# A change to a kernel

A Trainium2 kernel in raw Bass. Each change is traced through the code before it is run; then its result is given, and at the end why.

## The inputs

From the reference program:

~~~python
kernel_name = 'mk_seq_postln_d2_jaxref_r8_3b80ca'
~~~

The reference program's inputs, by name, type and shape:

~~~text
L0_attn_x: float32 [1, 1024, 256]
L0_attn_z: float32 [4, 256, 256]
L0_attn_W_bc: float32 [128, 256]
L0_attn_W_dt: float32 [256, 64]
L0_attn_b_dt: float32 [256]
L0_attn_A_log: float32 [256, 32]
L0_attn_D_param: float32 [256]
L0_ffn_wq_gate: int32 [704, 256]
L0_ffn_s_gate: float32 [704]
L0_ffn_wq_up: int32 [704, 256]
L0_ffn_s_up: float32 [704]
L0_ffn_wq_down: int32 [256, 704]
L0_ffn_s_down: float32 [256]
L1_attn_W_in_states: float32 [512, 256]
L1_attn_W_in_gates: float32 [512, 256]
L1_attn_conv_w: float32 [512, 4]
L1_attn_conv_b: float32 [512]
L1_attn_W_dt: float32 [128, 512]
L1_attn_W_b: float32 [16, 512]
L1_attn_W_c: float32 [16, 512]
L1_attn_W_dtproj: float32 [512, 128]
L1_attn_b_dtproj: float32 [512]
L1_attn_A_log: float32 [512, 16]
L1_attn_D: float32 [512]
L1_attn_W_out: float32 [256, 512]
L1_ffn_ln1_w: float32 [256]
L1_ffn_ln2_w: float32 [256]
L1_ffn_wq: float32 [256, 2048]
L1_ffn_wk: float32 [256, 2048]
L1_ffn_wv: float32 [256, 2048]
L1_ffn_wo: float32 [2048, 256]
L1_ffn_gate_w: float32 [16, 256]
L1_ffn_eg_w: float32 [16, 176, 256]
L1_ffn_eu_w: float32 [16, 176, 256]
L1_ffn_ed_w: float32 [16, 256, 176]
L1_ffn_sg_w: float32 [352, 256]
L1_ffn_su_w: float32 [352, 256]
L1_ffn_sd_w: float32 [256, 352]
~~~

## The kernel

This version passes the check below. Parts that the changes do not touch are left out, as marked.

~~~python
from collections import deque
from contextlib import ExitStack
from dataclasses import dataclass
from functools import partial
import numpy as np
import concourse.bass as bass
from concourse import mybir
ALU = mybir.AluOpType
ACT = mybir.ActivationFunctionType
AX = mybir.AxisListType
F32 = mybir.dt.float32
BF16 = mybir.dt.bfloat16
I32 = mybir.dt.int32
P = 128
TOKENS, DIM = 1024, 256
SIZES = (256, 256, 256, 256)
CHUNKS, LAST = len(SIZES), len(SIZES) - 1
START = [sum(SIZES[:c]) for c in range(CHUNKS)]
T, TB = max(SIZES), max(SIZES) // P
KD = DIM // P
# ... lines 21 to 23 left out
FT = -(-HIDDEN0 // P)
ZERO_POINT = 128.0
INNER1, STATE1, TAPS = 512, 16, 4
K1 = INNER1 // P
HALVES1 = K1 // 2
PAIR = 2
HEADS, HEAD = 16, 128
EXPERTS, TOPK, EXPERT_I, SHARED_I = 16, 6, 176, 352
MT = EXPERTS * EXPERT_I // P
# ... lines 33 to 36 left out
PARTS = 3
UNITS = (STATE0, STATE1 * HALVES1)
STATES = (STATE0, STATE1)
SCAN_BANKS, DRIVES, SLOTS, ROWS, PROBS = 3, 3, 3, 5, 4
WO_GROUP = 4
GROUPS = [list(range(i, min(i + 2, MT + ST))) for i in range(MT, MT + ST, 2)]
GROUPS += [list(range(i, min(i + 2, MT))) for i in range(0, MT, 2)]
N_GROUPS = len(GROUPS)
SHARED_GROUPS = -(-ST // 2)
# ... lines 46 to 48 left out
LENT = 2
# ... lines 50 to 52 left out
def last_in(slot):
    return GROUP_OF[max(range(slot, len(FETCHES), DEPTH))]
# ... lines 55 to 72 left out
SCORED = [(c, h, qb) for c in range(CHUNKS) for h in range(HEADS) for qb in range(blocks(c))]
PRODUCTS = [(c, h, j) for c in range(CHUNKS) for h in range(HEADS) for j in range(key_groups(c))]
class Signal:
    def __init__(self, sem, per, step=1):
        self.sem, self.per, self.step = sem, per, step
    def at(self, c, i=-1):
        return (c * self.per + (i if i >= 0 else self.per + i) + 1) * self.step
class Order:
    def __init__(self, sem):
        self.sem, self.count = sem, 0
# ... lines 83 to 88 left out
    def wait_ge(self, signal, c, i=-1):
        self.wait_value(signal.sem, signal.at(c, i))
# ... lines 91 to 93 left out
            self.engine.wait_ge(sem, value)
class Idle:
# ... lines 96 to 102 stand in the diff
    fetch_head = rms_square = rms_mean = rms_scale = rms_turn = residual = place = make_v = make_qk = nothing
    score = invert = turn = apply = even_out = turn_out = project_out = nothing
    fetch_expert = store = route = route_rank = route_pick = turn_weights = up_gate = up = weigh_up = down = nothing
    finish_sum = finish = nothing
# ... lines 107 to 109 left out
class Stage:
    run: partial
    parts: tuple
    after: tuple = ()
    gives: tuple = ()
    bank: tuple = ()
    among: tuple = WORK
    until: tuple = ()
    lag: float = 0.2
    user: tuple = ()
    holder: tuple = ()
# ... lines 121 to 131 left out
DMA = "sp", 0.3
TABLE = 1.3
class Lane:
    def __init__(self, stages, bonus=0.0, window=12):
        self.stages, self.bonus, self.window = stages, bonus, window
        self.queue, self.over = deque(), False
    def candidates(self):
        while len(self.queue) < self.window and not self.over:
            stage = next(self.stages, "over")
            if stage == "over":
                self.over = True
            elif stage is None:
                break
            else:
                self.queue.append([stage, 0, 0.0])
        blocked = set()
        for entry in self.queue:
            stage, i, _ = entry
            if stage.parts[i][0] not in blocked:
                yield entry
            blocked.update(engine for engine, _ in stage.parts[i:])
    def emitted(self, entry, over):
        entry[1] += 1
        entry[2] = over
        if entry[1] == len(entry[0].parts):
            self.queue.remove(entry)
class Units:
    def __init__(self, p, reached):
        self.p, self.reached, self.order, self.next = p, reached, [], [(0, 0), (0, 0)]
    def lanes(self):
        return [Lane(self.fetches(), 1.0, 1), Lane(self.decays(), 0.9), Lane(self.drives()), Lane(self.scans()),
                Lane(self.weighs(), 0.15), Lane(self.carries(), 1.0), Lane(self.adds()), Lane(self.skips(), 0.5)]
# ... lines 164 to 249 left out
    def adds(self):
        for unit in self.each():
# ... lines 252 to 259 left out
                            ("y", 0, layer + half))
            elif c == 0:
# ... lines 262 to 269 stand in the diff
    def skips(self):
        for unit in self.each():
# ... lines 272 to 279 left out
class Chain:
    def __init__(self, p):
        self.p = p
    def lanes(self):
        return [Lane(self.first(), 1.0, 8), Lane(self.second(), 1.5, 16)]
    def softplus(self, c, g, given, use):
        p, size, layer = self.p, SIZES[c], min(g, 1)
        yield Stage(partial(p.softplus_abs, c, g), (act(size, size),), (given,), (("abs", c, g),),
                    user=("softplus", c, g))
        yield Stage(partial(p.softplus_x, c, g), (dve(size, size),), (("abs", c, g),),
# ... lines 290 to 303 stand in the diff
                        until=("read", "dt", c))
            yield from self.softplus(c, 0, ("dt", c), ("dt", c))
    def normalize(self, c, j):
# ... lines 307 to 310 left out
        after = (("out", c - 2),) if j == 2 and c > 1 else ()
# ... lines 312 to 321 left out
        size, n = SIZES[c], blocks(c)
# ... lines 323 to 339 left out
        for kt in range(K1 + 1):
# ... lines 341 to 355 left out
    def behind(self, c):
        p = self.p
        size, n = SIZES[c], blocks(c)
# ... lines 359 to 362 left out
        yield Stage(partial(p.to_tokens, c, 2), (pe_turn(2 * n),), (("s2", c),),
                    (("tok", c, 2), ("scratch", "y", c)), ("tok", c, 2), until=("normed", c, 2))
        yield from self.normalize(c, 2)
    def second(self):
# ... lines 367 to 375 stand in the diff
    def lanes(self):
        return [Lane(self.into_heads(), 0.4, 8), Lane(self.projections(), 0.4, 8), Lane(self.scores(), 0.5, 6),
                Lane(self.products(), 0.6, 8), Lane(self.results(), 0.7, 8), Lane(self.experts(), 0.3, 2),
                Lane(self.routing(), 0.8, 8), Lane(self.hidden(), 0.5, 6), Lane(self.weighed(), 0.6, 4),
                Lane(self.sums(), 0.7, 6)]
    def rms(self, c, r, given):
        p, size, n = self.p, SIZES[c], blocks(c)
# ... lines 383 to 386 left out
        free = ()
        if c:
            free = (("raised", c - 1, N_GROUPS - 1),) if r else (("qk_mm", c - 1, HEADS - 1), ("v_mm", c - 1, HEADS - 1))
        yield Stage(partial(p.rms_turn, c, r), (pe_turn(2 * n), act(size + 90, size + 90)),
                    (("scaled", c, r), *free), (("hT", c, r), ("hn", c, r)), ("rms", c, r))
    def into_heads(self):
        p = self.p
        for c in range(CHUNKS):
            for h in range(HEADS):
# ... lines 396 to 402 stand in the diff
                if c:
                    yield Stage(partial(p.place, c, h), (DMA,), self.kv_free(c, h), (("past", c, h),), lag=4.0)
    def kv_free(self, c, h):
        bc, bh = divmod(c * HEADS + h - 3, HEADS)
        free = (("av", bc, bh),) if bc >= 0 else ()
# ... lines 408 to 410 left out
    def past(self, c, h):
        return (("past", c, h),) if c else ()
    def projections(self):
        p = self.p
        for c in range(CHUNKS):
            size, n = SIZES[c], blocks(c)
            for h in range(HEADS):
# ... lines 418 to 420 left out
                bc, bh = divmod(c * HEADS + h - 2, HEADS)
                if bc >= 0:
                    given += (("scored", bc, bh),)
                yield Stage(partial(p.make_qk, c, h), (pe(*[size] * 4), act(size, size)), given,
                            (("qk", c, h), ("qk_mm", c, h)), ("qk", c, h))
    def scores(self):
# ... lines 427 to 433 stand in the diff
            if bc >= 0:
                after += (("evened", bc, bh),)
# ... lines 436 to 439 left out
    def products(self):
        p = self.p
        def turn(i):
# ... lines 443 to 445 left out
            after = (("probs", c, h, blocks(c) - 1),)
# ... lines 447 to 460 left out
        for i, (c, h, j) in enumerate(PRODUCTS):
            first = c and (h, j) == (0, 0)
# ... lines 463 to 468 left out
    def results(self):
        p = self.p
        for c in range(CHUNKS):
            n, size = blocks(c), SIZES[c]
            for h in range(HEADS):
                yield Stage(partial(p.invert, c, h), (dve(2),), (("probs", c, h, n - 1),), (("inverse", c, h),))
                bc, bh = divmod(c * HEADS + h - 2, HEADS)
                free = (("aoT", bc, bh),) if bc >= 0 else ()
                yield Stage(partial(p.even_out, c, h), (act(*[HEAD + 100] * n),),
                            (("av", c, h), ("inverse", c, h), *free), (("evened", c, h),))
                bc, bh = divmod(c * HEADS + h - 4, HEADS)
                free = (("x4", bc, bh // WO_GROUP),) if bc >= 0 else ()
                yield Stage(partial(p.turn_out, c, h), (pe_turn(n), act(size)), (("evened", c, h), *free),
                            (("aoT", c, h),), ("out", c, h))
                if h % WO_GROUP == WO_GROUP - 1:
# ... lines 484 to 490 stand in the diff
            for n in range(len(FETCHES)):
                i = n % DEPTH
# ... lines 493 to 499 stand in the diff
                    after = (("qk_mm", c, HEADS - 4 + LENT), ("v_mm", c, HEADS - 4 + LENT))
                yield Stage(partial(p.fetch_expert, c, n), (DMA,), after, (("expert", c, n),), lag=4.5)
# ... lines 502 to 514 left out
    def hidden(self):
        p = self.p
        for c in range(CHUNKS):
            for g, tiles in enumerate(GROUPS):
                width = len(tiles) * SIZES[c]
                free = (("down", c, g - 3),) if g >= 3 else ()
# ... lines 521 to 532 left out
    def sums(self):
        p = self.p
        for c in range(CHUNKS):
            n = blocks(c)
            for g, tiles in enumerate(GROUPS):
                done = "raised" if g < SHARED_GROUPS else "weighted"
                yield Stage(partial(p.down, c, g), (pe(*[DIM] * len(tiles) * n),), ((done, c, g),),
                            (("down", c, g),), ("acc", c) if g == 0 else (), until=("moe", c) if g == 0 else ())
            yield Stage(partial(p.finish_sum, c), (("dve", 1.0 + 0.85 * n), POOL_POWER),
# ... lines 542 to 554 stand in the diff
    while True:
        best = None
        for lane in lanes:
            for entry in lane.candidates():
                stage, i, ready = entry
                engine, us = stage.parts[i]
# ... lines 561 to 586 left out
        engine, us = stage.parts[i]
# ... lines 588 to 641 left out
def build_program(nc, d, out):
    ctx = ExitStack()
    with ctx:
        def sb(name, shape, dt=F32):
            return ctx.enter_context(nc.sbuf_tensor(name, shape, dt))
        def many(name, n, shape, dt=F32):
            return [sb(f"{name}{i}", shape, dt) for i in range(n)]
        def semaphore(name):
            return ctx.enter_context(nc.semaphore(name))
        def signal(name, per, step=1):
            return Signal(semaphore(name), per, step)
# ... lines 653 to 664 left out
        ident_b = sb("ident_b", [P, P], BF16)
        mask_b = sb("mask_b", [P, P], BF16)
        earlier = sb("earlier", [P, EXPERTS * EXPERTS], BF16)
        spread_b = sb("spread_b", [PARTS * EXPERTS, MT * P], BF16)
# ... lines 669 to 671 left out
        d0_plus1 = sb("d0_plus1", [P, KD])
# ... lines 673 to 677 left out
        wq_gate = sb("wq_gate", [P, KD, HIDDEN0], I32)
        wq_up = sb("wq_up", [P, KD, HIDDEN0], I32)
        wq_down = sb("wq_down", [P, FT, DIM], I32)
        w_in1 = sb("w_in1", [P, KD, 2 * INNER1])
        w_x1 = sb("w_x1", [P, K1, P + 2 * STATE1])
        w_dtproj = sb("w_dtproj", [P, INNER1])
        w_out1 = sb("w_out1", [P, K1, DIM])
        w_router = sb("w_router", [P, KD, EXPERTS])
        w_gate0, w_up0, w_down0 = (w[:, :, :].bitcast(F32) for w in (wq_gate, wq_up, wq_down))
        h_end = [sb("h_end0", [P, STATE0, KD]), sb("h_end1", [P, STATE1, K1])]
        a_rate = [a0, a1]
# ... lines 689 to 709 stand in the diff
        xn = s
        x3 = many("x3", 2, [P, TB, DIM])
        hn = sb("hn", [P, TB, DIM])
        hTs = many("hT", 2, [P, KD, T])
        x4 = sb("x4", [P, TB, DIM])
        stats_b = many("stats_b", 3, [P, TB, 10])
        w_o = sb("w_o", [P, HEADS, DIM])
# ... lines 717 to 744 left out
        first_in = semaphore("first_in")
        ffn_in = semaphore("ffn_in")
        mamba_in = semaphore("mamba_in")
        moe_in = semaphore("moe_in")
        FIRST_IN, FFN_IN, MAMBA_IN, MOE_IN = 4 * 16, 3 * 16, 4 * 16, 6 * 16
        zeroed = Signal(semaphore("zeroed"), 5)
        a_raised = Signal(semaphore("a_raised"), 2)
        a_ready = Signal(semaphore("a_ready"), 3)
        halved = Signal(semaphore("halved"), 3)
        adjusted = Signal(semaphore("weights_adjusted"), 4)
        rows_in = [semaphore(f"rows_in{i}") for i in range(len(rows))]
        decayed = semaphore("decayed")
        driven = semaphore("driven")
        scanned = semaphore("scanned")
        weighed = semaphore("weighed")
        carried = semaphore("carried")
        added = semaphore("added")
# ... lines 762 to 768 stand in the diff
        dt_mm = signal("dt_mm", 1)
        sp_abs = [signal("softplus0_abs", 2), signal("softplus1_abs", 4)]
# ... lines 771 to 774 left out
        w_ready = [signal("w0_ready", 1), signal("w1_ready", 2)]
        tok_mm = signal("to_tokens_mm", 3)
# ... lines 777 to 790 left out
        gate_tanh = signal("gate_tanh", 2)
        gate_ready = signal("gate_ready", 2)
# ... lines 793 to 799 stand in the diff
        delta_mm = signal("delta_mm", 2)
        y_gated = signal("y_gated", 1)
# ... lines 802 to 811 left out
        kv_in = [semaphore(f"kv_in{i}") for i in range(len(kv))]
        kv_stored = [signal(f"kv_stored{i}", HEADS // 2, 16) for i in range(2)]
        qk_mm = signal("qk_mm", HEADS)
        q_ready = signal("q_ready", HEADS)
        k_ready = signal("k_ready", HEADS)
        v_mm = signal("v_mm", HEADS)
        v_ready = signal("v_ready", HEADS)
        score_mm = semaphore("score_mm")
        neg_max = semaphore("neg_max")
        exped = semaphore("exped")
        inverted = signal("inverted", HEADS)
        turn_mm = semaphore("turn_mm")
        pt_scalar = semaphore("pt_moved_scalar")
        pt_vector = semaphore("pt_moved_vector")
# ... lines 826 to 851 left out
        def wait_unit(e, sem, c, layer, k=-1):
            if c >= 0:
                e.wait_value(sem, plan.unit[c, layer, k if k >= 0 else UNITS[layer] + k] + 1)
# ... lines 855 to 860 left out
        def wait_slot_free(e, c, layer, k):
            before = plan.unit[c, layer, k] - len(state)
            if before >= 0:
                bc, bl, bk = plan.order[before]
                if bc == 0:
                    e.wait_value(summed, plan.sum_of[bc, bl, bk] + 1)
                else:
                    e.wait_value(added, plan.add_of[bc, bl, bk + (bk % STATES[bl] == 0)] + 1)
# ... lines 869 to 873 left out
                e.wait_value(added, plan.add_of[c, layer, k] + 1)
# ... lines 875 to 883 stand in the diff
            at = plan.users.index(user)
# ... lines 885 to 889 left out
            elif kind == "y":
                e.wait_ge(tok_mm, which[0], 2)
# ... lines 892 to 927 left out
        def wait_kv_free(e, c, h):
# ... lines 929 to 934 left out
            if bh == HEADS - 1:
                for i in KV_HALVES:
                    e.wait_ge(moe_down, bc, last_in(i))
        def wait_probs_free(e, c, h, qb):
            u = scores(c, h, qb) - 1 - len(probs)
            if u >= 0:
                bc, bh, _ = SCORED[u]
                e.wait_value(turn_mm, turns(bc, bh, key_groups(bc) - 1))
# ... lines 943 to 953 left out
        def by_tile(t, size):
            return t.rearrange("p (a b) -> p a b", b=size)
        class Sync(Idle):
            engine = "sp"
            def __init__(self, e):
                self.e, self.dma = e, e.engine.dma_start
            def begin(self):
                for tile, name in ((cols[:, :], "cols"), (w_bc0[:, :, :], "w_bc0"), (w_dt0[:, :], "w_dt0"),
# ... lines 962 to 984 stand in the diff
                e.wait_ge(rows_stored[layer], c)
                src = bc_of(layer, c)[part_of(layer, k)[1]].partition_broadcast(P)
                self.dma(rows[g % len(rows)][:, :, 0:SIZES[c]], src).then_inc(rows_in[g % len(rows)], 16)
            def fetch_head(self, c, h):
                e = self.e
                bc, bh = divmod(head(c, h) - 4, HEADS)
                if bc >= 0:
                    e.wait_ge(qk_mm, bc, bh)
                    e.wait_ge(v_mm, bc, bh)
                if h == LENT:
                    e.wait_ge(moe_down, c - 1, last_in(HEAD_SLOT))
                self.dma(head_w[h % 4][:, :], d["w_head"][h]).then_inc(head_in[h % 4].sem, 16)
            def place(self, c, h):
# ... lines 998 to 1002 left out
                self.dma(kv[kv_slot(c, h)][:, :, 0:START[c]],
                         kv_dram[h, :, :, 0:START[c]]).then_inc(kv_in[kv_slot(c, h)], 16)
            def fetch_expert(self, c, n):
# ... lines 1006 to 1008 left out
                elif i in OWN:
                    e.wait_ge(moe_down, c - 1, last_in(i))
# ... lines 1011 to 1028 left out
        class Tensor(Idle):
# ... lines 1030 to 1038 left out
            def take(self, use, signal_, c, n=-1):
                return self.take_bank(plan.bank[use], signal_.sem, signal_.at(c, n))
# ... lines 1041 to 1050 left out
            def add_up(self, g, c, layer, k):
# ... lines 1052 to 1059 left out
                to = sum_of(c, layer, half)
                for i in range(PAIR):
                    done = self.matmul(to[:, i, :], ident[:, :], tiles[:, i, :], start=n == 0 and i == 0,
                                       stop=n == STATES[layer] - 1, skip_group_check=True)
                done.then_inc(summed, 1)
# ... lines 1065 to 1072 stand in the diff
                size = SIZES[c]
                self.e.wait_ge(dbc_ready, c)
                b = self.take(("dt", c), sp_x[0], c)
                for k in range(KD):
                    mm = self.project(b[:, k * size:(k + 1) * size], [w_dt0[:, k * P:(k + 1) * P]],
                                      [dbc[0:RANK0, 0:size]])
                mm.then_inc(dt_mm.sem, 1)
# ... lines 1080 to 1086 stand in the diff
                size = SIZES[c]
                self.e.wait_ge(normed, c, j)
                b = self.take(("ch", c, j), xT_ready, c, j)
                self.turned(b, [(k * size + tb * P, xn[:, tb * DIM + k * P:tb * DIM + (k + 1) * P])
                                for k in range(KD) for tb in range(blocks(c))]).then_inc(ch_mm.sem, 1)
            def ffn_up(self, c, i):
                e, n, size = self.e, min(P, HIDDEN0 - i * P), SIZES[c]
                e.wait_ge(xT_ready, c, 0)
                e.wait_ge(adjusted, 0, 2)
# ... lines 1096 to 1295 left out
        class Scalar(Idle):
# ... lines 1297 to 1299 left out
            def begin(self):
                self.e.wait_value(first_in, FIRST_IN)
                for tile, name, n in ((a0, "A_log0", STATE0), (a1, "A_log1", STATE1)):
                    at, size = COLS[name]
                    self.activation(tile[:, :, :], cols[:, at:at + size].rearrange("p (k n) -> p k n", n=n),
                                    ACT.Exp).then_inc(a_raised.sem, 1)
            def decay(self, g, c, layer, k):
# ... lines 1307 to 1309 left out
                before = g - len(scan_bank)
                if before >= 0:
# ... lines 1312 to 1314 left out
                    else:
                        e.wait_value(weighed, before + 1)
# ... lines 1317 to 1323 stand in the diff
                if c == LAST:
                    return
# ... lines 1326 to 1330 left out
            def dbc(self, c):
# ... lines 1332 to 1335 left out
                self.activation(dbc[:, 0:size], bank_of("dbc", c)[:, 0:size], ACT.Copy).then_inc(dbc_ready.sem, 1)
                e.wait_ge(dbc_ready, c)
# ... lines 1338 to 1340 left out
            def softplus_abs(self, c, g):
# ... lines 1342 to 1352 left out
            def softplus_log(self, c, g):
# ... lines 1354 to 1356 left out
                self.activation(es, es, ACT.Exp, scale=-1.0).then_inc(sp_exp[layer].sem, 1)
# ... lines 1358 to 1371 left out
                                scale=half_b1[0:n, i:i + 1]).then_inc(ffn_tanh.sem, 1)
            def hs(self, c, g):
# ... lines 1374 to 1387 stand in the diff
                e, size = self.e, SIZES[c]
                b = bank_of("x", c)
# ... lines 1390 to 1398 left out
            def gate(self, c, g):
# ... lines 1400 to 1403 left out
                                by_tile(bank_of("gate", c, g)[:, 0:2 * size], size), ACT.Tanh,
# ... lines 1405 to 1509 left out
        class Vector(Idle):
# ... lines 1511 to 1535 left out
            def chore(self, i):
                e = self.e
                if i < 3:
                    e.wait_value(ffn_in, FFN_IN)
                    weight = (wq_gate, wq_up, wq_down)[i]
                    self.ts(weight[:, :, :].bitcast(F32), weight[:, :, :], -ZERO_POINT, None,
                            ALU.add).then_inc(adjusted.sem, 1)
                elif i == 3:
                    e.wait_value(mamba_in, MAMBA_IN)
                    self.ts(w_x1[:, :, :], w_x1[:, :, :], 0.5, None, ALU.mult).then_inc(adjusted.sem, 1)
            def scan(self, i, g, c, layer, k):
                e, size, (half, n) = self.e, SIZES[c], part_of(layer, k)
                kt = PAIR * half + i
                if i == 0:
                    e.wait_value(decayed, g + 1)
                    e.wait_value(driven, g + 1)
# ... lines 1552 to 1554 left out
                done = e.engine.tensor_tensor_scan(states, states, drive[g % len(drive)][:, i, 0:size],
                                                   h_end[layer][:, n, kt:kt + 1], ALU.mult, ALU.add)
                if i == PAIR - 1:
                    done.then_inc(scanned, 1)
            def weigh(self, g, c, layer, k):
# ... lines 1560 to 1563 left out
                self.tt(slot_of(c, layer, k), by_tile(unit_bank(g, size), size), rows_of(g, c, 1),
                        ALU.mult).then_inc(weighed, 1)
            def skip0(self, c):
                e, y, size = self.e, sum_of(c, 0, 0), SIZES[c]
# ... lines 1568 to 1574 stand in the diff
                wait_sum(e, c, 1, half)
                e.wait_ge(halved, 0, 0)
                for i in range(PAIR):
                    kt = PAIR * half + i
                    self.stt(hs[:, kt, 0:size], hs[:, kt, 0:size], half_d1[:, kt:kt + 1], y[:, i, :], ALU.mult,
                             ALU.add).then_inc(skipped1.sem, 1)
            def softplus_x(self, c, g):
# ... lines 1582 to 1588 left out
                            ALU.max).then_inc(sp_x[layer].sem, 1)
            def softplus_sum(self, c, g):
# ... lines 1591 to 1597 stand in the diff
                e.wait_ge(sp_ln[layer], c, half)
                self.settle()
                self.tt(ls, ls, cs, ALU.min).then_inc(*self.order.tick())
                self.settle()
                self.tt(cs, es, cs, ALU.subtract).then_inc(*self.order.tick())
                e.wait_ge(sp_x[layer], c, 2 * half + 1)
# ... lines 1604 to 1611 stand in the diff
                    e.wait_ge(hs_ready, c)
# ... lines 1613 to 1620 stand in the diff
                self.settle()
                for tb in range(len(x)):
# ... lines 1623 to 1625 left out
            def scaled(self, to, x, st):
                for tb, (t, tokens) in enumerate(zip(to, x)):
                    done = self.ts(t, tokens, st[:, tb, 6:7], st[:, tb, 9:10], ALU.subtract, ALU.mult)
# ... lines 1629 to 1631 left out
            def norm_stats(self, c, j):
                self.e.wait_ge(tok_mm, c, j)
                self.statistics(self.tokens(c, j), stats[(3 * c + j) % 2]).then_inc(var_ready.sem, 1)
            def norm_scale(self, c, j):
                e, st, x = self.e, stats[(3 * c + j) % 2], self.tokens(c, j)
                e.wait_ge(rstd, c, j)
                if j < 2:
                    if j == 0:
                        wait_scratch(e, "ffn", c)
                    to = [xn[:, tb * DIM:(tb + 1) * DIM] for tb in range(blocks(c))]
                else:
                    e.wait_ge(moe_added, c - 2)
                    to = [x3[c % 2][:, tb, :] for tb in range(blocks(c))]
                self.scaled(to, x, st).then_inc(normed.sem, 1)
            def ffn_up(self, c, i):
                e, n, size = self.e, min(P, HIDDEN0 - i * P), SIZES[c]
                b, to = bank_of("ffn", c, i), hid[0:n, i, 0:size]
                e.wait_ge(ffn_tanh, c, i)
                self.stt(to, to, 1.0, b[0:n, 0:size], ALU.add, ALU.mult).then_inc(ffn_gated.sem, 1)
                e.wait_ge(halved, 0)
                e.wait_ge(ffn_gated, c, i)
                self.stt(to, b[0:n, size:2 * size], gate_up[0:n, i:i + 1], to, ALU.mult,
                         ALU.mult).then_inc(hid_ready.sem, 1)
            def ffn_down(self, c):
# ... lines 1656 to 1658 left out
                for k in range(KD):
                    done = self.stt(s[:, k * size:(k + 1) * size], b[:, k * size:(k + 1) * size], col("s_down", k),
                                    xT[0][:, k, 0:size], ALU.mult, ALU.add)
                done.then_inc(ffn_added.sem, 1)
            def conv_taps(self, c, kt):
                e, size = self.e, SIZES[c]
                e.wait_ge(y_mm, c - 1)
                e.wait_ge(hs_in, c, kt // 2)
                self.ts(hs[:, kt, 0:size], pad_hs[:, kt, 0:size], col("conv_w", kt * TAPS), col("conv_b", kt),
                        ALU.mult, ALU.add).then_inc(*self.order.tick())
                for j in range(1, TAPS):
                    self.settle()
# ... lines 1671 to 1683 stand in the diff
                e.wait_ge(gate_tanh, c, g)
                self.stt(to, to, 1.0, by_tile(bank_of("gate", c, g)[:, 0:2 * size], size), ALU.add,
                         ALU.mult).then_inc(gate_ready.sem, 1)
            def gate_y(self, c):
# ... lines 1688 to 1690 left out
                self.stt(hs[:, :, 0:size], gate[:, :, 0:size], 0.5, hs[:, :, 0:size], ALU.mult,
                         ALU.mult).then_inc(y_gated.sem, 1)
# ... lines 1693 to 1698 left out
            def rms_mean(self, c, r):
                e, st, n = self.e, stats_b[r], blocks(c)
                e.wait_ge(squared[r], c)
                self.ts(st[:, 0:n, 1], st[:, 0:n, 0], 1.0 / DIM, RMS_EPS, ALU.mult, ALU.add).then_inc(mean_sq[r].sem, 1)
            def rms_scale(self, c, r):
# ... lines 1704 to 1707 left out
                done.then_inc(rms_scaled[r].sem, 1)
# ... lines 1709 to 1817 left out
            def weigh_up(self, c, g):
# ... lines 1819 to 1824 left out
                self.tt(to, to, bank_of("moe_weigh", c, g)[:, 0:upto], ALU.mult).then_inc(moe_weighed.sem, 1)
            def finish_sum(self, c):
# ... lines 1827 to 1832 left out
                self.statistics([x4[:, tb, :] for tb in range(n)], st).then_inc(final_var.sem, 1)
# ... lines 1834 to 1839 left out
        class Pool(Idle):
            engine = "pool"
            def __init__(self, e):
                self.e, self.tt = e, e.engine.tensor_tensor
            def drive(self, g, c, layer, k):
                e, size, (half, _) = self.e, SIZES[c], part_of(layer, k)
# ... lines 1846 to 1852 stand in the diff
                if c == 0 or n == 0:
                    return
                e.wait_value(weighed, g + 1)
                to = sum_of(c, layer, half)
                if n > 1:
                    e.wait_value(added, plan.add_of[c, layer, k - 1] + 1)
                    so_far = to
# ... lines 1860 to 1866 stand in the diff
                        e.wait_ge(skipped1, c - 1)
                self.tt(to, so_far, slot_of(c, layer, k), ALU.add).then_inc(added, 1)
            def to_power(self, st, to, of, n):
                return self.tt(st[:, 0:n, to], st[:, 0:n, of], neg_half[:, 0:n], ALU.pow)
# ... lines 1871 to 1886 left out
        vector = Vector(Stream(nc.vector), Order(semaphore("vector_order")))
# ... lines 1888 to 1936 left out
    earlier = np.tile((e[None, :] < e[:, None]).astype(np.float32).reshape(1, -1), (P, 1))
    arrays = {
        "x0T": tiles_of(a["L0_attn_x"][0].T),
# ... lines 1940 to 1942 left out
        "wq_gate": tiles_of(a["L0_ffn_wq_gate"].T),
        "wq_up": tiles_of(a["L0_ffn_wq_up"].T),
        "wq_down": tiles_of(a["L0_ffn_wq_down"].T),
        "w_in1": tiles_of(np.concatenate([a["L1_attn_W_in_states"], a["L1_attn_W_in_gates"]]).T),
        "w_x1": tiles_of(np.concatenate([a["L1_attn_W_dt"], a["L1_attn_W_b"], a["L1_attn_W_c"]]).T),
        "w_dtproj": a["L1_attn_W_dtproj"].T,
        "w_out1": tiles_of(a["L1_attn_W_out"].T),
        "w_router": tiles_of(a["L1_ffn_gate_w"].T),
        "w_head": qkv,
        "w_o": tiles_of(a["L1_ffn_wo"]),
# ... lines 1953 to 1967 left out
~~~

## The check

Each version is built for the chip and then run in the instruction-level simulator with its race detector on. The run must end, and the outputs must be finite and agree with the reference within bounds. A version can fail by a data race, a semaphore race, a deadlock, NaN or inf, wrong values, a read of memory that it has not written, or a refusal by the build. The simulator fills memory that was never written with NaN and refuses most reads of bytes that still belong to an earlier tile. The race detector takes semaphore waits and drains, with what follows from them, as order. Queue order serves between TensorE's matmuls and transposes, except in the row-tile case below; on another engine it does not order a compute instruction's write after an earlier compute instruction's read, whatever the distance. It also counts as data races, when nothing orders them, two engines on one PSUM bank and 32-partition quadrant, reads included; two matmuls from different row tiles of one tiling mode into one bank and quadrant; and two Pool instructions in which different Q7 cores both read or both write the same 16 partitions, the cores being counted from each operand's start partition. A wait on an engine's compute instruction covers its earlier compute instructions. Most reads of SBUF or PSUM bytes last written under another tensor's name are refused, padding included.

## Change 1, to the kernel above

~~~diff
--- before.py
+++ after.py
@@ -96,7 +96,7 @@
     engine = None
     def nothing(self, *_):
         pass
-    load_x = dbc = project_dt = softplus_abs = softplus_x = softplus_log = softplus_sum = chore = nothing
+    load = load_x = dbc = project_dt = softplus_abs = softplus_x = softplus_log = softplus_sum = chore = nothing
     fetch = decay = drive = scan = weigh = carry = add_up = skip0 = skip1 = nothing
     to_tokens = norm_stats = norm_scale = to_channels = ffn_up = ffn_down = hs = nothing
     conv_taps = conv_silu = x_proj = project_delta = gate = gate_y = project_y = nothing
@@ -262,8 +262,8 @@
                 yield Stage(run, (pe(size, size),), (("weigh", g),), (("add", g),))
             elif n:
                 after = [("weigh", g)]
-                if n == 1 and layer == 0 and c > 1:
-                    after.append(("tok", c - 2, 0))
+                if n == 1 and layer == 0:
+                    after.append(("tok", c - 1, 0))
                 elif n == 1 and layer == 1 and (half or c > 1):
                     after.append(("y", c, 1) if half else ("y", c - 1, 2))
                 yield Stage(run, (pool(PAIR * size),), tuple(after), (("add", g),))
@@ -290,14 +290,15 @@
                     (("x", c, g), ("read", *use)))
         yield Stage(partial(p.softplus_log, c, g), (("act", 2 * TABLE + act(2 * size, 2 * size)[1]),),
                     (("abs", c, g),), (("log", c, g),))
-        before = (("decays", c - 1, layer), ("drives", c - 1, layer)) if c else ()
+        b = c - 1 if layer else c - 2
+        before = (("decays", b, layer), ("drives", b, layer)) if b >= 0 else ()
         yield Stage(partial(p.softplus_sum, c, g), (dve(size, *[2 * size] * 5),),
                     (("log", c, g), ("x", c, g), *before), (("delta", c, g), ("scratch", "softplus", c, g)))
     def first(self):
         p = self.p
         for c in range(CHUNKS):
             size = SIZES[c]
-            yield Stage(partial(p.load_x, c), (DMA,), (("y", c - 1, 0),) if c else (), (("x0", c),), lag=4.0)
+            yield Stage(partial(p.load_x, c), (DMA,), (("y", c - 2, 0),) if c > 1 else (), (("x0", c),), lag=4.0)
             yield Stage(partial(p.dbc, c), (pe(size, size), act(size)), (("x0", c), ("first",)),
                         (("dbc", c), ("rows0", c)), ("dbc", c))
             yield Stage(partial(p.project_dt, c), (pe(size, size),), (("dbc", c),), (("dt", c),), ("dt", c),
@@ -367,9 +368,16 @@
         for c in range(CHUNKS):
             yield from self.between(c)
             yield from self.behind(c)
+LOADS = ("wq_gate", "wq_up", "wq_down", "w_in1", "w_x1", "w_dtproj", "w_out1", "w_router", "earlier", "mask_b",
+         "ident_b", "spread_b", "w_o")
+FFN_LOADS, MAMBA_LOADS = 3, 7
+def load_lane(p):
+    for i in range(len(LOADS)):
+        yield Stage(partial(p.load, i), (DMA,), (("scan", i + 1),), (("in", i),), lag=6.0)
 def chore_lane(p):
     for i, us in enumerate((1.8, 1.0, 1.2, 0.5)):
-        yield Stage(partial(p.chore, i), (("dve", us),), (("loaded", i),), (("adjusted", i),))
+        yield Stage(partial(p.chore, i), (("dve", us),), (("in", (FFN_LOADS if i < 3 else MAMBA_LOADS) - 1),),
+                    (("adjusted", i),))
 class Attention:
     def __init__(self, p):
         self.p = p
@@ -396,7 +404,7 @@
                 if h == 0:
                     yield from self.rms(c, 0, ("x3", c))
                 bc, bh = divmod(c * HEADS + h - 4, HEADS)
-                after = (("qk_mm", bc, bh), ("v_mm", bc, bh)) if bc >= 0 else ()
+                after = (("qk_mm", bc, bh), ("v_mm", bc, bh)) if bc >= 0 else (("scan", UNITS[0] - 1),)
                 if c and h == LENT:
                     after += (("down", c - 1, last_in(HEAD_SLOT)),)
                 yield Stage(partial(p.fetch_head, c, h), (DMA,), after, (("head_w", c, h),), lag=4.0)
@@ -427,7 +435,7 @@
         p = self.p
         for u, (c, h, qb) in enumerate(SCORED):
             seen, n = keys(c, qb), blocks(c)
-            after = (("qk", c, h), ("loaded", 4), *self.past(c, h))
+            after = (("qk", c, h), ("in", len(LOADS) - 1), *self.past(c, h))
             if u >= PROBS:
                 after += (("turned", *SCORED[u - PROBS][0:2]),)
             bc, bh = divmod(c * HEADS + h - 4, HEADS)
@@ -484,7 +492,7 @@
                     g = h // WO_GROUP
                     free = (("out", c - 1),) if c and g == 0 else ()
                     yield Stage(partial(p.project_out, c, g), (pe(*[DIM] * WO_GROUP * n), dve(n * DIM)),
-                                (("aoT", c, h), ("loaded", 4), *free), (("x4", c, g),), ("wo", c, g))
+                                (("aoT", c, h), ("in", len(LOADS) - 1), *free), (("x4", c, g),), ("wo", c, g))
     def experts(self):
         p = self.p
         for c in range(CHUNKS):
@@ -493,7 +501,7 @@
                 if n >= DEPTH:
                     after = (("down", c, GROUP_OF[n - DEPTH]),)
                 elif i in OWN:
-                    after = (("down", c - 1, last_in(i)),) if c else ()
+                    after = (("down", c - 1, last_in(i)),) if c else (("scan", UNITS[0] - 1),)
                 elif i in KV_HALVES:
                     after = (("av", c, HEADS - 1),)
                 else:
@@ -542,13 +550,12 @@
                         (("down", c, N_GROUPS - 1), ("residual", c)), (("moe", c), ("out_rstd", c)))
             yield Stage(partial(p.finish, c), (dve(*[DIM] * n),), (("out_rstd", c),), (("out", c),), holder=(c, 2))
             yield Stage(partial(p.store, c), (DMA,), (("out", c),), (("hn", c, 2),), lag=4.0)
-LOADED = {("first",): 9.0, ("loaded", 0): 20.0, ("loaded", 1): 22.0, ("loaded", 2): 24.0, ("loaded", 3): 30.0,
-          ("loaded", 4): 40.0}
+LOADED = {("first",): 5.5}
 def weave(p):
     reached, bank, busy_until = dict(LOADED), {}, dict.fromkeys(range(5), 0.0)
     held, scans_over, users, scratch_free, holders, hn_free, clock = {}, False, [], 0.0, [], 0.0, dict.fromkeys(("pe", "dve", "act", "pool", "sp"), 0.0)
     units = Units(p, reached)
-    lanes = [*Chain(p).lanes(), Lane(chore_lane(p), 0.5), *units.lanes(), *Attention(p).lanes()]
+    lanes = [*Chain(p).lanes(), Lane(load_lane(p), 0.5), Lane(chore_lane(p), 0.5), *units.lanes(), *Attention(p).lanes()]
     def places(stage):
         choices = stage.among + (WIDE_SCANS if stage.among == WIDE else SCANS)
         return [choice for choice in choices if all(b in busy_until for b in choice)]
@@ -689,21 +696,21 @@
         def col(name, i=0, rows=P):
             at, _ = COLS[name]
             return cols[0:rows, at + i:at + i + 1]
-        x0 = sb("x0T", [P, KD, T])
+        x0s = many("x0T", 2, [P, KD, T])
         dbc = sb("dbcT", [P, T])
-        delta = [sb("delta0T", [P, KD, T]), sb("delta1T", [P, K1, T])]
-        w = [sb("w0T", [P, KD, T]), sb("w1T", [P, K1, T])]
+        delta0s, delta1 = many("delta0T", 2, [P, KD, T]), sb("delta1T", [P, K1, T])
+        w0s, w1 = many("w0T", 2, [P, KD, T]), sb("w1T", [P, K1, T])
         hid = sb("hiddenT", [P, FT, T])
         pad_hs = sb("pad_hs", [P, K1, T + TAPS - 1])
         hs = sb("hsT", [P, K1, T])
-        gate = sb("gateT", [P, K1, T])
+        gate = pad_hs[:, :, TAPS - 1:]
         time_step = sb("time_stepT", [P, T])
         bc1 = sb("bc1T", [2 * STATE1, T])
         s = sb("sT", [P, KD * T])
         xT = many("xT", 2, [P, KD, T])
         drive = many("drive", DRIVES, [P, PAIR, T])
         state = many("state", SLOTS, [P, PAIR, T])
-        sum0 = many("sum0_", 2, [P, PAIR, T])
+        sum0 = sb("sum0", [P, PAIR, T])
         sum1 = sb("sum1", [P, PAIR, T])
         rows = many("bc_rows", ROWS, [P, 2, T])
         stats = many("stats", 2, [P, TB, 10])
@@ -762,7 +769,7 @@
         summed = semaphore("summed")
         skipped0 = signal("skipped0", KD)
         skipped1 = signal("skipped1", K1)
-        x0_in = signal("x0_in", 1, 16)
+        x0_in = [Signal(semaphore(f"x0_in{i}"), 1, 16) for i in range(2)]
         dbc_mm = signal("dbc_mm", 1)
         dbc_ready = signal("dbc_ready", 1)
         rows_stored = [signal("rows0_stored", 2, 16), signal("rows1_stored", 2, 16)]
@@ -793,7 +800,7 @@
         conv_done = signal("conv_done", K1)
         conv_tanh = signal("conv_tanh", K1)
         hs_ready = signal("hs_ready", K1)
-        pad_ready = signal("pad_ready", 1)
+        pad_ready = signal("pad_ready", K1)
         x_mm = signal("x_proj_mm", 1)
         bc_ready = signal("bc_ready", 1)
         ts_ready = signal("time_step_ready", 1)
@@ -875,9 +882,13 @@
         def sum_of(c, layer, half):
             if c == 0:
                 return bank_of("sum", layer, half)[:, 0:PAIR * SIZES[0]].rearrange("p (a b) -> p a b", a=PAIR)
-            return (sum1 if layer else sum0[c % 2])[:, :, 0:SIZES[c]]
+            return (sum1 if layer else sum0)[:, :, 0:SIZES[c]]
         def wait_rows(e, g):
             e.wait_value(rows_in[g % len(rows)], (g // len(rows) + 1) * 16)
+        def delta_of(layer, c):
+            return delta1 if layer else delta0s[c % 2]
+        def w_of(layer, c):
+            return w1 if layer else w0s[c % 2]
         def rows_of(g, c, which):
             return rows[g % len(rows)][:, which:which + 1, 0:SIZES[c]].to_broadcast([P, PAIR, SIZES[c]])
         def wait_scratch(e, *user):
@@ -962,23 +973,22 @@
                                    (ident[:, :], "ident")):
                     self.dma(tile, d[name]).then_inc(first_in, 16)
             def load_x(self, c):
-                e = self.e
-                e.wait_ge(skipped0, c - 1)
-                self.dma(x0[:, :, 0:SIZES[c]], d["x0T"][:, :, START[c]:START[c] + SIZES[c]]).then_inc(x0_in.sem, 16)
-                if c == 0:
-                    self.dma(wq_gate[:, :, :], d["wq_gate"]).then_inc(ffn_in, 16)
-                    self.dma(wq_up[:, :, :], d["wq_up"]).then_inc(ffn_in, 16)
-                    self.dma(wq_down[:, :, :], d["wq_down"]).then_inc(ffn_in, 16)
-                    self.dma(w_in1[:, :, :], d["w_in1"]).then_inc(mamba_in, 16)
-                    self.dma(w_x1[:, :, :], d["w_x1"]).then_inc(mamba_in, 16)
-                    self.dma(w_dtproj[:, :], d["w_dtproj"]).then_inc(mamba_in, 16)
-                    self.dma(w_out1[:, :, :], d["w_out1"]).then_inc(mamba_in, 16)
-                    self.dma(w_o[:, :, :], d["w_o"]).then_inc(moe_in, 16)
-                    self.dma(w_router[:, :, :], d["w_router"]).then_inc(moe_in, 16)
-                    self.dma(earlier[:, :].bitcast(I32), d["earlier"]).then_inc(moe_in, 16)
-                    self.dma(mask_b[:, :].bitcast(I32), d["mask_b"]).then_inc(moe_in, 16)
-                    self.dma(ident_b[:, :].bitcast(I32), d["ident_b"]).then_inc(moe_in, 16)
-                    self.dma(spread_b[:, :].bitcast(I32), d["spread_b"]).then_inc(moe_in, 16)
+                e, x0 = self.e, x0s[c % 2]
+                e.wait_ge(skipped0, c - 2)
+                self.dma(x0[:, :, 0:SIZES[c]], d["x0T"][:, :, START[c]:START[c] + SIZES[c]]).then_inc(x0_in[c % 2].sem, 16)
+            def load(self, i):
+                name = LOADS[i]
+                whole = {"wq_gate": wq_gate, "wq_up": wq_up, "wq_down": wq_down, "w_in1": w_in1, "w_x1": w_x1,
+                         "w_out1": w_out1, "w_router": w_router, "w_o": w_o}
+                words = {"earlier": earlier, "mask_b": mask_b, "ident_b": ident_b, "spread_b": spread_b}
+                if name in whole:
+                    to = whole[name][:, :, :]
+                elif name in words:
+                    to = words[name][:, :].bitcast(I32)
+                else:
+                    to = w_dtproj[:, :]
+                loaded = ffn_in if i < FFN_LOADS else mamba_in if i < MAMBA_LOADS else moe_in
+                self.dma(to, d[name]).then_inc(loaded, 16)
             def fetch(self, g, c, layer, k):
                 e = self.e
                 e.wait_value(weighed, g - len(rows) + 1)
@@ -1065,8 +1075,8 @@
             def dbc(self, c):
                 e, size = self.e, SIZES[c]
                 e.wait_value(first_in, FIRST_IN)
-                e.wait_ge(x0_in, c)
-                b = self.take(("dbc", c), dbc_ready, c)
+                e.wait_ge(x0_in[c % 2], c // 2)
+                b, x0 = self.take(("dbc", c), dbc_ready, c), x0s[c % 2]
                 self.project(b[:, 0:size], [w_bc0[:, k, :] for k in range(KD)],
                              [x0[:, k, 0:size] for k in range(KD)]).then_inc(dbc_mm.sem, 1)
             def project_dt(self, c):
@@ -1080,7 +1090,7 @@
             def to_tokens(self, c, j):
                 self.e.wait_ge((skipped0, ffn_added, mamba_added)[j], c)
                 b = self.take(("tok", c, j), normed, c, j)
-                src = by_tile(s[:, 0:KD * SIZES[c]], SIZES[c]) if j else sum0[c % 2][:, :, 0:SIZES[c]]
+                src = by_tile(s[:, 0:KD * SIZES[c]], SIZES[c]) if j else sum0[:, :, 0:SIZES[c]]
                 self.turned(b, [(tb * DIM + k * P, src[:, k, tb * P:(tb + 1) * P])
                                 for tb in range(blocks(c)) for k in range(KD)]).then_inc(tok_mm.sem, 1)
             def to_channels(self, c, j):
@@ -1317,7 +1327,7 @@
                 to = unit_bank(g, size)
                 for i in range(PAIR):
                     kt = PAIR * half + i
-                    done = self.activation(to[:, i * size:(i + 1) * size], delta[layer][:, kt, 0:size], ACT.Exp,
+                    done = self.activation(to[:, i * size:(i + 1) * size], delta_of(layer, c)[:, kt, 0:size], ACT.Exp,
                                            scale=a_rate[layer][:, kt, n:n + 1])
                 done.then_inc(decayed, 1)
             def carry(self, g, c, layer, k):
@@ -1374,14 +1384,14 @@
                 e, size = self.e, SIZES[c]
                 e.wait_ge(hs_mm, c, g)
                 e.wait_ge(pad_ready, c - 1)
+                e.wait_ge(y_gated, c - 1)
                 if c == 0:
                     e.wait_ge(zeroed, 0)
                 self.activation(pad_hs[:, 2 * g:2 * g + 2, TAPS - 1:TAPS - 1 + size],
                                 by_tile(bank_of("hs", c, g)[:, 0:2 * size], size), ACT.Copy).then_inc(hs_in.sem, 1)
             def conv_silu(self, c, kt):
                 e, size = self.e, SIZES[c]
-                e.wait_ge(y_gated, c - 1)
-                e.wait_ge(conv_done, c, kt)
+                e.wait_ge(pad_ready, c, kt)
                 self.activation(gate[:, kt, 0:size], hs[:, kt, 0:size], ACT.Tanh,
                                 scale=0.5).then_inc(conv_tanh.sem, 1)
             def x_proj(self, c):
@@ -1568,7 +1578,7 @@
                 wait_sum(e, c, 0, 0)
                 e.wait_ge(a_ready, 0)
                 for k in range(KD):
-                    self.stt(sum0[c % 2][:, k, 0:size], x0[:, k, 0:size], d0_plus1[:, k:k + 1], y[:, k, :],
+                    self.stt(sum0[:, k, 0:size], x0s[c % 2][:, k, 0:size], d0_plus1[:, k:k + 1], y[:, k, :],
                              ALU.mult, ALU.add).then_inc(skipped0.sem, 1)
             def skip1(self, c, half):
                 e, y, size = self.e, sum_of(c, 1, half), SIZES[c]
@@ -1591,7 +1601,7 @@
                 e, size, layer, half = self.e, SIZES[c], min(g, 1), max(g - 1, 0)
                 xs, es, ls = (hid[:, 2 * i:2 * i + 2, 0:size] for i in range(3))
                 cs = by_tile(s[:, 0:KD * size], size)
-                to, to_w = (t[layer][:, 2 * half:2 * half + 2, 0:size] for t in (delta, w))
+                to, to_w = (t(layer, c)[:, 2 * half:2 * half + 2, 0:size] for t in (delta_of, w_of))
                 e.wait_ge(sp_exp[layer], c, half)
                 self.settle()
                 self.ts(cs, es, 1.0, -1.0, ALU.add, ALU.add).then_inc(*self.order.tick())
@@ -1604,8 +1614,8 @@
                 self.settle()
                 self.tt(cs, cs, xs, ALU.add).then_inc(*self.order.tick())
                 self.settle()
-                wait_unit(e, decayed, c - 1, layer)
-                wait_unit(e, driven, c - 1, layer)
+                wait_unit(e, decayed, c - 1 if layer else c - 2, layer)
+                wait_unit(e, driven, c - 1 if layer else c - 2, layer)
                 self.tt(to, cs, ls, ALU.add).then_inc(delta_ready[layer].sem, 1)
                 e.wait_ge(delta_ready[layer], c, half)
                 if layer:
@@ -1613,8 +1623,8 @@
                     self.stt(to_w, hs[:, 2 * half:2 * half + 2, 0:size], 0.5, to, ALU.mult,
                              ALU.mult).then_inc(w_ready[1].sem, 1)
                 else:
-                    e.wait_ge(x0_in, c)
-                    self.tt(to_w, to, x0[:, :, 0:size], ALU.mult).then_inc(w_ready[0].sem, 1)
+                    e.wait_ge(x0_in[c % 2], c // 2)
+                    self.tt(to_w, to, x0s[c % 2][:, :, 0:size], ALU.mult).then_inc(w_ready[0].sem, 1)
             def statistics(self, x, st):
                 for tb, tokens in enumerate(x):
                     self.e.engine.bn_stats(st[:, tb, 0:6], tokens).then_inc(*self.order.tick())
@@ -1671,13 +1681,13 @@
                     done = self.stt(hs[:, kt, 0:size], pad_hs[:, kt, j:j + size], col("conv_w", kt * TAPS + j),
                                     hs[:, kt, 0:size], ALU.mult, ALU.add)
                     done.then_inc(*(self.order.tick() if j < TAPS - 1 else (conv_done.sem, 1)))
+                e.wait_ge(conv_done, c, kt)
+                self.copy(pad_hs[:, kt, 0:TAPS - 1], pad_hs[:, kt, size:size + TAPS - 1]).then_inc(pad_ready.sem, 1)
             def conv_silu(self, c, kt):
                 e, size = self.e, SIZES[c]
                 e.wait_ge(conv_tanh, c, kt)
                 self.stt(hs[:, kt, 0:size], gate[:, kt, 0:size], 1.0, hs[:, kt, 0:size], ALU.add,
                          ALU.mult).then_inc(hs_ready.sem, 1)
-                if kt == K1 - 1:
-                    self.copy(pad_hs[:, :, 0:TAPS - 1], pad_hs[:, :, size:size + TAPS - 1]).then_inc(pad_ready.sem, 1)
             def gate(self, c, g):
                 e, size = self.e, SIZES[c]
                 to = gate[:, 2 * g:2 * g + 2, 0:size]
@@ -1846,7 +1856,7 @@
                 e.wait_ge(w_ready[layer], c, half)
                 wait_rows(e, g)
                 e.wait_value(scanned, g - len(drive) + 1)
-                self.tt(drive[g % len(drive)][:, :, 0:size], w[layer][:, PAIR * half:PAIR * (half + 1), 0:size],
+                self.tt(drive[g % len(drive)][:, :, 0:size], w_of(layer, c)[:, PAIR * half:PAIR * (half + 1), 0:size],
                         rows_of(g, c, 0), ALU.mult).then_inc(driven, 1)
             def add_up(self, g, c, layer, k):
                 e, (half, n) = self.e, part_of(layer, k)
@@ -1860,7 +1870,7 @@
                 else:
                     so_far = slot_of(c, layer, k - 1)
                     if layer == 0:
-                        e.wait_ge(tok_mm, c - 2, 0)
+                        e.wait_ge(tok_mm, c - 1, 0)
                     elif half:
                         e.wait_ge(skipped1, c, PAIR - 1)
                     else:
~~~

### Trace

1. Hunks in order.
- `Idle` gains `load`.
- Pool `add_up` stages depend on `("tok", c - 1, 0)`.
- Layer-0 `softplus_sum` looks back two chunks, and so does `load_x`.
- `load_lane` spreads 13 weight DMAs after scans 1 to 13. `chore_lane`, `fetch_head`, `score`, `project_out` and `fetch_expert` get new plan keys, and `LOADED` shrinks to `("first",)`.
- `x0s`, `delta0s` and `w0s` are pairs, `sum0` is single, and `gate` is a view of `pad_hs` from column 3.
- `x0_in` is two signals, and `pad_ready` counts K1 = 4.
- Sync `load_x` and `load`, PE `dbc` and `to_tokens`, Scalar `decay`, `hs` and `conv_silu`, Vector `skip0`, `softplus_sum`, `conv_taps` and `conv_silu`, and Pool `drive` and `add_up` follow suit.

2. Space. Each [P, 2, 256] F32 tile is 2048 bytes per partition. Added: x0, delta0 and w0, 6144. Removed: gate [P, 4, 256] 4096 and one sum0 2048, 6144. The net growth is 0 bytes.

3. Load counts. Indices 0-2 go to `ffn_in`: 3*16 = FFN_IN. Indices 3-6 (`w_in1, w_x1, w_dtproj, w_out1`) go to `mamba_in`: 64 = MAMBA_IN. Indices 7-12 are six DMAs on `moe_in`: 96 = MOE_IN. Every name lands in `whole`, `words` or the `w_dtproj` branch, and the bitcasts match the removed lines. The chore waits `ffn_in` and `mamba_in` at full counts, so partial arrivals cannot release it.

4. Can a load be stuck behind its own consumer? Load i is planned after scan i+1, at most scan 13, and has no semaphore wait of its own. It only follows earlier SP instructions. The first chore is planned after `("in", 2)`, and scores after `("in", 12)`. The stage that gives `("scan", g)` is among left-out lines; nothing printed contradicts the key.

5. x0 pair. c=0 and c=1 wait at(-2) = -2 and at(-1) = 0. Negative targets already occur in `e.wait_ge(moe_added, c - 2)` with c=0, so the wrapper copes with them. c=2 waits skipped0(0) = 2, both k reads of slot 0. The PE `dbc(0)` read and the `w` read precede it through dt, delta, decay and sum. Readers wait `x0_in[c % 2]` at (c//2+1)*16: 16, 16, 32, 32. The c=2 DMA on semaphore 0 starts only after skipped0(0), hence after the waits for 16, so one slot's increments never mix.

6. The gate `skipped0(c-1)` before `dbc(c)` is gone. What did it cover? The single tile `dbc` is read by PE `project_dt(c-1)` and by the row-storing DMAs. Scalar `dbc(c)` now may run while chunk c-1 units scan. Its waits stand in lines 1332 to 1335, which are left out; four lines leave room for `dbc_mm`, `dt_mm` and `rows_stored` waits, but they are not printed. The same lines would decide whether the chunk c stores mix with the chunk c-1 count on `rows0_stored`. This stays open and lowers confidence.

7. delta0 and w0. For c=2, slot 0 is written after `wait_unit(decayed, 0, 0)` and `wait_unit(driven, 0, 0)`, the last Scalar and Pool readers. For c<2 `wait_unit` skips, and the slots are fresh. Layer 1 keeps c-1. `decay` and `drive` both select by c, and their `*_ready` counts are unchanged. The shared `hid`/`s` scratch still goes through the plan's users.

8. Single sum0. skip0(0) writes it, reading the PSUM sum. PE `to_tokens(0, 0)` reads it after skipped0(0). Pool `add_up` for c=1, n=1 first writes it after `tok_mm` (0, 0). n=2 onward waits `added`. skip0(1) works in place, element for element, after `wait_sum`. For c=3 the wait is tok_mm(2, 0). All write-after-read pairs have a wait.

9. Could that wait make a cycle? The add (2,0,1) needs tok(1,0), a PE stage of lane `second` behind the `behind(0)` PE stages, which need the layer-1 units of chunk 0. If (2,0) units were ordered ahead of (0,1) units, three state slots could fill: (2,0,0) and (2,0,1) are freed only by that add. Which layer goes next is chosen in lines 164 to 249, left out. Nothing printed forces the bad order, but the margin shrinks by one chunk. This is the second open point.

10. gate inside pad_hs. Row kt has 259 columns, and gate is columns 3..258. Taps j=0..3 read 0..258 of row kt. Then `e.wait_ge(conv_done, c, kt)` closes the reads, and the copy takes 256..258 to 0..2 without overlap. Scalar `conv_silu` waits `pad_ready` (c, kt), value 4c+kt+1, so taps and copy are complete before tanh overwrites 3..258. The hs values it reads are covered by the same wait.

11. Next chunk. `hs(c, g)` waits pad_ready(c-1) = 4c and y_gated(c-1). The latter follows Vector's last reads of gate, so columns 3..258 may be overwritten, while 0..2 keep the carry. For c=0 both targets are 0 and `zeroed` covers the padding. The y_gated wait removed from `conv_silu` is earned earlier on the same Scalar queue.

12. Does y_gated in `hs` block decays that gate_y(c-1) needs? In lane `second`, DVE parts of `between(c)` are blocked behind the DVE part of gate_y(c-1), and hs(c) needs the normalised chunk c. So hs(c) is emitted after gate_y(c-1) and its decays.

13. Tanh of the gate projection writes the same view. It already had to follow Vector's `conv_silu` read of the old gate tile, the same point that now ends the row's conv use. Its waits are left out but unaltered. Operands stay at partition 0, F32, 4-byte aligned: legal on Scalar and Vector.

14. Weighing. No printed line gives a certain failure. The riskiest new access is tanh and gate data written into `pad_hs`, closed by `self.e`'s `pad_ready` (c, kt) wait and by `y_gated` (c-1) in `hs`. Remaining risk lies in the unseen dbc waits (a race) and in the unit order (a deadlock). The forecast is that the version passes.

Verdict before the run: it passes the check (chance of passing: 68 in 100).

### Result

The version passed the check.

## Why change 1 passed

A near version failed with a semaphore race:

~~~text
SemaphoreRace: PE (I-1063) waits for semaphore $123 x0_in >= 16, which can be met by SP (I-53) (incremented it to 16) and also by SP (I-54) (incremented it to 32): on hardware the wait may pass after either.
~~~

From that version to this one:

~~~diff
--- before.py
+++ after.py
@@ -770,5 +770,5 @@
         skipped0 = signal("skipped0", KD)
         skipped1 = signal("skipped1", K1)
-        x0_in = signal("x0_in", 1, 16)
+        x0_in = [Signal(semaphore(f"x0_in{i}"), 1, 16) for i in range(2)]
         dbc_mm = signal("dbc_mm", 1)
         dbc_ready = signal("dbc_ready", 1)
@@ -976,5 +976,5 @@
                 e, x0 = self.e, x0s[c % 2]
                 e.wait_ge(skipped0, c - 2)
-                self.dma(x0[:, :, 0:SIZES[c]], d["x0T"][:, :, START[c]:START[c] + SIZES[c]]).then_inc(x0_in.sem, 16)
+                self.dma(x0[:, :, 0:SIZES[c]], d["x0T"][:, :, START[c]:START[c] + SIZES[c]]).then_inc(x0_in[c % 2].sem, 16)
             def load(self, i):
                 name = LOADS[i]
@@ -1076,5 +1076,5 @@
                 e, size = self.e, SIZES[c]
                 e.wait_value(first_in, FIRST_IN)
-                e.wait_ge(x0_in, c)
+                e.wait_ge(x0_in[c % 2], c // 2)
                 b, x0 = self.take(("dbc", c), dbc_ready, c), x0s[c % 2]
                 self.project(b[:, 0:size], [w_bc0[:, k, :] for k in range(KD)],
@@ -1624,5 +1624,5 @@
                              ALU.mult).then_inc(w_ready[1].sem, 1)
                 else:
-                    e.wait_ge(x0_in, c)
+                    e.wait_ge(x0_in[c % 2], c // 2)
                     self.tt(to_w, to, x0s[c % 2][:, :, 0:size], ALU.mult).then_inc(w_ready[0].sem, 1)
             def statistics(self, x, st):
~~~

Change 1 lets `load_x` run two chunks ahead. Its guard is now `e.wait_ge(skipped0, c - 2)`, whose target is 0 at c = 1, so the loads of chunks 0 and 1 can both be in flight. With a single `x0_in`, their increments share one count, and `>= 16` does not say which load landed. The message names this: PE's wait for 16 can be met by SP I-53 (to 16) or I-54 (to 32). These are likely the loads of chunks 0 and 1, and the wait is likely the one in `dbc(0)`.

The Trainium skill's DMA page gives the reason: a load posts its 16 through engines that finish independently, so two DMAs in flight need one semaphore each where a wait counts only one of them.

The passing code has `x0_in[c % 2]` with `e.wait_ge(x0_in[c % 2], c // 2)`, giving targets 16, 16, 32, 32. Within one slot, chunk 2's load waits for `skipped0(0)` = 2. That follows the Vector wait in `softplus_sum(0)` and, through dt, PE's wait in `dbc(0)`. Chunk 3 waits for 4 in the same way. No slot has two loads in flight. Before the change, `e.wait_ge(skipped0, c - 1)` kept the loads apart on the single semaphore.

On a chip. No chip run of this version is shown, and a pass in the simulator leaves that open.

The trace in hindsight. The forecast was right. Step 5 decided it: the targets 16, 16, 32, 32 and "one slot's increments never mix" recount correctly and are exactly what the near version lacked. Step 14 named the `gate` view in `pad_hs` as the riskiest access instead; steps 10 and 11 close the conv part from printed waits.

Steps 4, 6, 9 and 13 rested on left-out lines: the stage giving `("scan", g)`, Scalar's waits in `dbc`, the unit order, and the gate tanh waits. The pass settles the two open doubts, of steps 6 and 9, for the checker: no race was reported around the earlier `dbc`, and no deadlock arose from the new `tok_mm` wait.

To carry over. When a prefetch is deepened by moving its guard back a chunk, check that each load that can be in flight beside another and is waited for alone has its own semaphore as well as its own buffer, and that a slot's next load follows every wait on its previous count, or the increments which that wait counted.
